# A change to a kernel

A Trainium2 kernel in Tile. Each change is traced through the code before it is run; then its result is given, and at the end why.

## The inputs

From the reference program:

~~~python
kernel_name = 'mk_cond_resid_d1_seqx_r2_324d77'
_drawn_inputs = setup_inputs
def setup_inputs(seed: int=0):
    np.random.seed(seed)
    _w = jnp.asarray
    def _rec_inputs():
        import jax
        import jax.numpy as jnp
        _rk = jax.random.key(seed)
        x = 7.22e-05 + 1 * jax.random.normal(jax.random.fold_in(_rk, 1), (16, 512, 1024), jnp.float32)
        _lenS = 512 - jax.random.randint(jax.random.fold_in(_rk, 7), (16,), 0, max(1, 512 // 4) + 1, jnp.int32)
        _lenS2 = 512 - jax.random.randint(jax.random.fold_in(_rk, 8), (16,), 0, max(1, 512 // 4) + 1, jnp.int32)
        cond_2048 = jax.random.bernoulli(jax.random.fold_in(_rk, 11), 0.5063, (16, 1024)).astype(jnp.float32)
        return (x, cond_2048)
    x, cond_2048 = _rec_inputs()
    def _L0_cond_setup():
        import jax, jax.numpy as jnp
        import numpy as np
        NH = 8
        NEG = -1e+30
        key = jax.random.key(seed)
        k1, k2, k3, k4 = jax.random.split(key, 4)
        B, D, T = (4, 512, 1024)
        x = jax.random.normal(k1, (B, D, T), dtype=jnp.float32)
        mask = jax.random.randint(k2, (B, T), 0, 2).astype(jnp.float32)
        lim = float(np.sqrt(6.0 / (D + D)))
        Wq = jax.random.uniform(k3, (D, D), dtype=jnp.float32, minval=-lim, maxval=lim)
        Wo = jax.random.uniform(k4, (D, D), dtype=jnp.float32, minval=-lim, maxval=lim)
        return {'x': x, 'mask': mask, 'Wq': Wq, 'Wo': Wo}
    _L0_cond_all = _L0_cond_setup()
    _L0_cond_in = {k: v for k, v in _L0_cond_all.items() if k in ('Wq', 'Wo')}
    del _L0_cond_all
    return {'x': x, 'cond_2048': cond_2048, 'L0_cond_Wq': _L0_cond_in['Wq'], 'L0_cond_Wo': _L0_cond_in['Wo']}
def setup_inputs(seed=0):
    import zlib
    import numpy as np
    out = dict(_drawn_inputs(seed))
    spreads = {}
    factors = {}
    for name, (base, spread) in spreads.items():
        noise = np.random.default_rng([zlib.crc32(name.encode()), seed]).standard_normal(out[name].shape)
        drawn = base * np.exp(spread * noise) if base else spread * noise
        out[name] = jnp.asarray(drawn.astype(out[name].dtype))
    for name, factor in factors.items():
        out[name] = (out[name] * factor).astype(out[name].dtype)
    return out
~~~

## The kernel

This version passes the check below. Parts that the changes do not touch are left out, as marked.

~~~python
from contextlib import ExitStack, contextmanager
import numpy as np
import concourse.bacc as bacc
import concourse.bass as bass
import concourse.tile as tile
from concourse import mybir
from concourse.bass_utils import run_bass_kernel_spmd
from concourse.masks import make_identity
F32 = mybir.dt.float32
F32R = mybir.dt.float32r
F16 = mybir.dt.float16
I32 = mybir.dt.int32
AF = mybir.ActivationFunctionType
ALU = mybir.AluOpType
AX = mybir.AxisListType
PS = bass.MemoryType.PSUM
P = 128
D = 512
T = 1024
H = 8
DK = 64
NP = H // 2
DC = D // P
TB = T // P
SCALE = 0.125
NEG = -1.0e30
C = 544
CT = C - 512
CQ = C + 2
HG = H // 2
NB = TB + 1
NMIN = 384
MMAX = 60.0
MMIN = 2.0 ** -13
SX = 256.0
SW = 4096.0
XMAX = 32768.0
WMAX = 16384.0
HPO = 300
FIRST = {544: 40, 528: 54, 512: 0}
class Fast:
    def __init__(self, ctx, tc, x, x_nat, mask_t, wq_t, wo_t, out):
# ... lines 43 to 47 left out
        pool = lambda name, bufs, **k: ctx.enter_context(tc.tile_pool(name=name, bufs=bufs, **k))
        self.const = pool("const", 1)
        self.one = pool("one", 1)
# ... lines 51 to 53 left out
        self.ps_0 = self.begun.enter_context(tc.tile_pool(name="ps_0", bufs=2, space=PS))
        self.ps_w = self.begun.enter_context(tc.tile_pool(name="ps_w", bufs=1, space=PS))
        self.context_out, self.left, self.read = None, [], []
        self.main = lambda: pool("ps_s", 1, space=PS).tile([P, 6, 512], F32, tag="s", name="pss")
# ... lines 58 to 66 left out
    def sb(self, shape, dt, tag, bufs=1):
        return self.one.tile(shape, dt, tag=tag, bufs=bufs, name=tag)
    def pm(self, shape):
        return self.ps_m.tile(shape, F32, tag="m", name="pm")
    def setup(self, mask_t):
        nc, const = self.nc, self.const
        B = self.B
        fixed = self.fixed = lambda name, shape, dt=F32: const.tile(shape, dt, name=name)
# ... lines 75 to 82 left out
        def iota(name, shape, pattern, base=0, mult=0, dt=F32):
            t = fixed(name, shape, dt)
            nc.gpsimd.iota(t, pattern=pattern, base=base, channel_multiplier=mult,
                           allow_small_or_imprecise_dtypes=True)
            return t
# ... lines 88 to 102 left out
        for a in sorted(set(self.wide)):
            k = self.wide.index(a)
            nc.gpsimd.memset(self.cap[:, k:k + self.wide.count(a)], float(a))
        self.later16 = fixed("later16", [P, B - 2, TB], F16)
# ... lines 107 to 132 left out
    def load(self, name, c, half=None, after=None):
        if name not in self.w:
            self.w[name] = tuple(self.fixed("w" + name + k, [P, DC, D], F16) for k in "hl")
        cols = slice(0, D) if half is None else slice(half * D // 2, (half + 1) * D // 2)
        raw = self.sb([P, D], F32, "xa", 13)[:, cols]
        self.once(self.nc.sync.dma_start(out=raw, in_=self.src[name][c * P:(c + 1) * P, cols]), after)
        self.raw[name, c, half] = raw, cols
    def split(self, name, c, half=None):
        nc = self.nc
        raw, cols = self.raw[name, c, half]
        hi, lo = (w[:, c, cols] for w in self.w[name])
        nc.scalar.activation(hi, raw, AF.Copy, scale=SW)
        nc.vector.scalar_tensor_tensor(lo, raw, SW, hi, ALU.mult, ALU.subtract)
# ... lines 146 to 159 left out
        at = self.at16
# ... lines 161 to 167 left out
    def permute(self):
        nc, B = self.nc, self.B - 2
        at, mh = self.at16, self.later16
        each = self.sb([P, B, TB, B], F16, "ch", 2)
        nc.vector.tensor_tensor(each, at.unsqueeze(2).broadcast_to([P, B, TB, B]),
                                mh.rearrange("p b j -> p j b").unsqueeze(1).broadcast_to([P, B, TB, B]), ALU.mult)
        with nc.allow_low_precision(reason="one of the terms is 0 or 1, the others are 0"):
            nc.vector.tensor_reduce(self.later16, each, AX.X, ALU.add)
    def active(self, b0, b1):
        nc = self.nc
        if b0:
            mh = self.later16[:, b0 - 2:b1 - 2]
            self.act = mh, mh
            return
        B = b1 - b0
        mb = self.sb([P, B, TB], F32, "sc", 3)
        nc.vector.tensor_scalar(mb, self.mt[:, b0:b1], 0.5, None, ALU.is_gt)
        mh = self.sb([P, B, TB], F16, "mh")
        nc.vector.tensor_copy(mh, mb)
        self.act = mb, mh
    def slots(self, b0, b1):
        nc = self.nc
        B = b1 - b0
        NC = B * TB
# ... lines 192 to 205 left out
        slot = self.sb([P, NC], F32, "sc", 3)
# ... lines 207 to 226 left out
    def facts(self, b0, b1):
        self.facts_sums(b0, b1)
        self.facts_end(b0, b1)
    def facts_sums(self, b0, b1):
        nc = self.nc
        B = b1 - b0
# ... lines 233 to 249 left out
    def facts_end(self, b0, b1):
        nc = self.nc
        B = b1 - b0
        ok = self.ok[:, b0:b1]
        t = self.sb([P, B], F32, "sc", 3)
        pe = self.pm([P, B])
        nc.tensor.matmul(pe, lhsT=self.on16, rhs=self.whole_masks, start=True, stop=True)
        nc.vector.tensor_scalar(t, pe, float(T), None, ALU.is_equal)
        nc.vector.tensor_tensor(ok, ok, t, ALU.mult)
    def hot(self, b):
        nc = self.nc
        ol = self.st[b]["ol"] = self.sb([P, TB, P], F16, "tmp", 2)
        lo = self.lo[:, b]
        nc.vector.tensor_tensor(ol, self.io128.unsqueeze(1).broadcast_to([P, TB, P]),
                                lo.unsqueeze(2).broadcast_to([P, TB, P]), ALU.is_equal)
    def index(self, b):
# ... lines 266 to 273 left out
        i = s["at"] = nc.vector.tensor_scalar(s["idx"], pi, base, None, ALU.add).ins
        with self.behind(i):
# ... lines 276 to 281 left out
            A = s["A"] = self.wide[b]
# ... lines 283 to 287 left out
    def behind(self, *ins):
        with ExitStack() as st:
            for i in ins:
                st.enter_context(self.tc.issue_after(i))
            yield
    def once(self, dma, after):
        if after is not None:
            self.tc.add_manual_dep(dma.ins, after.name,
                                   mybir.DependencyInfo(mybir.DependencyClass.Sync, mybir.DependencyReason.DATA),
                                   reason="other transfers come first")
    def warm(self, n):
        t = self.ps_w.tile([P, P], F32, tag="av", name="warm")
        with self.behind(self.pe):
            for _ in range(n):
                self.nc.tensor.matmul(t, lhsT=self.on16, rhs=self.on16, start=True, stop=True)
    def needs(self, i, *others):
        for o in others:
            self.tc.add_manual_dep(i, o.name, mybir.DependencyInfo(mybir.DependencyClass.Sync, mybir.DependencyReason.DATA),
                                   reason="the same banks")
    def other_banks(self, i, *others):
        for o in others:
            self.tc.declare_no_dep(i, o, reason="other banks")
    def post(self, transfer, before=None, urgent=True):
        if self.paced:
            (self.urgent if urgent else self.spare).append([before, transfer])
        else:
            if before:
                before()
            transfer()
    def later(self, f):
        if self.paced:
            self.soon.append(f)
        else:
            f()
    def issue(self):
        line = self.urgent or self.spare
        if line:
            before, transfer = line.pop(0)
            if before:
                before()
            transfer()
        if self.spare and self.spare[0][0]:
            self.spare[0][0]()
            self.spare[0][0] = None
    def rows(self, idx, tile):
        n = idx.shape[0]
        with self.behind(*self.pool):
            dma = self.nc.gpsimd.indirect_dma_start(out=tile[:n], out_offset=None, in_=self.x,
                                                    in_offset=bass.IndirectOffsetOnAxis(ap=idx, axis=0))
        self.once(dma, self.beat)
        self.pool = [dma.ins]
        return tile
    def gather(self, b, j):
        self.post(lambda: self.gather_now(b, j))
    def gather_now(self, b, j):
        s = self.st[b]
        if j < 4:
            s["xa"].append(self.rows(s["idx"][:, j:j + 1], self.sb([P, D], F32, "xa", 13)))
        else:
            s["xt"] = self.rows(s["idx"][:s["A"] - 512, 4:5], self.sb([P, D], F32, "xt"))
    def start(self, b):
        s = self.st[b] = {"xa": [], "xx": [], "v": [], "c": [], "nm": [], "corr": [], "xm": []}
        s["ms2"] = self.sb([P, 2 * DC], F32, "ms2", 2)
    def load_half(self, b, k, after=None):
        c, h = k // 2, k % 2
        t = self.sb([P, T // 2], F32, *((("xm", 2), ("ub", 3), ("xi", 8), ("xi", 8))[k // 2 if b < 2 else 0]))
        self.once(self.nc.sync.dma_start(out=t, in_=self.x_nat[b, c * P:(c + 1) * P, h * T // 2:(h + 1) * T // 2]), after)
        self.st[b]["xm"].append(t)
    def sum_half(self, b, k):
        s = self.st[b]
        with self.behind(*self.exp):
            self.nc.scalar.activation(s["xm"][k], s["xm"][k], AF.Copy, accum_out=s["ms2"][:, k:k + 1])
    def load_all(self, b, c, after=None):
        if c == 0:
            self.st[b]["row"] = self.nc.values_load(self.first_row[0:1, b - 2:b - 1], engines=[mybir.EngineType.SP], min_val=0,
                                                    max_val=self.B - 1, skip_runtime_bounds_check_because="a rank's batch is one of all")
        t = self.sb([P, T], F32, "xm", 2)
        src = self.x_nat[bass.ds(self.st[b]["row"], 1), c * P:(c + 1) * P, :].rearrange("o p t -> (o p) t")
        self.once(self.nc.sync.dma_start(out=t, in_=src), after)
        self.st[b]["xm"].append(t)
    def xsplit(self, dst, src, scaled=False):
        nc = self.nc
        with self.tc.high_priority(offset=HPO):
            if scaled:
                nc.vector.tensor_copy(self.xh[dst], src)
                self.xs = nc.vector.tensor_tensor(self.xl[dst], src, self.xh[dst], ALU.subtract).ins
            else:
                nc.scalar.activation(self.xh[dst], src, AF.Copy, scale=SX)
                self.xs = nc.vector.scalar_tensor_tensor(self.xl[dst], src, SX, self.xh[dst], ALU.mult, ALU.subtract).ins
    def range_x(self, b, c):
        nc, s = self.nc, self.st[b]
        if c == 0:
            s["top4"] = self.sb([P, DC], F32, "top4", 2)
        nc.vector.tensor_reduce(s["top4"][:, c:c + 1], self.xh[:, c, :s["A"] + 1], AX.X, ALU.max, apply_absolute_value=True)
        if c == DC - 1:
            nc.vector.tensor_reduce(self.big[:, b:b + 1], s["top4"], AX.X, ALU.max)
    def range_w(self, name, c):
        k = self.B + DC * "qo".index(name) + c
        self.nc.vector.tensor_reduce(self.big[:, k:k + 1], self.w[name][0][:, c, :], AX.X, ALU.max, apply_absolute_value=True)
    def ranges(self):
        nc, B = self.nc, self.B
        ok = self.sb([P, B + 2 * DC], F16, "okr")
        nc.vector.tensor_scalar(ok[:, :B], self.big[:, :B], XMAX, None, ALU.is_le)
        nc.vector.tensor_scalar(ok[:, B:], self.big[:, B:], WMAX, None, ALU.is_le)
        pe = self.pm([P, B + 2 * DC])
        nc.tensor.matmul(pe, lhsT=self.on16, rhs=ok, start=True, stop=True)
        least = self.sb([P, 1], F32, "okl")
        nc.vector.tensor_reduce(least, pe, AX.X, ALU.min)
        nc.vector.tensor_scalar(least, least, float(P), None, ALU.is_equal)
        nc.vector.tensor_scalar(self.ok, self.ok, least, None, ALU.mult)
    def xt(self, b, k):
        nc, s = self.nc, self.st[b]
        A = s["A"]
        n = P if k < 4 else A - 512
        if n:
            x = s["xa"][k] if k < 4 else s["xt"]
            if b == 0:
                pt = self.ps_0.tile([P, 2, D], F32, tag="s", name="pss")[:, 0, :DC * n].rearrange("p (c n) -> p c n", c=DC)
# ... lines 406 to 423 left out
    def query(self, b, e, g):
# ... lines 425 to 427 left out
        A = s["A"]
# ... lines 429 to 437 left out
        with self.tc.high_priority(offset=HPO):
# ... lines 439 to 442 left out
    def qsplit(self, b, e):
        nc, s = self.nc, self.st[b]
        A = s["A"]
# ... lines 446 to 451 left out
        S = C if A > 512 else A
# ... lines 453 to 456 left out
        def spread():
            lo, up = slice(0, DK), slice(DK, P)
            nc.sync.dma_start(out=xx[lo, 0:2, :], in_=hl[lo, 0:2, :])
            nc.sync.dma_start(out=xx[up, 0:2, :], in_=hl[lo, 1:3, :])
            nc.sync.dma_start(out=xx[lo, 2:4, :], in_=hl[up, 0:2, :])
            self.last_xx = nc.sync.dma_start(out=xx[up, 2:4, :], in_=hl[up, 1:3, :]).ins
        self.later(spread)
        s["xx"].append(xx)
    def squares(self, v, dst, act=False, first=False):
        nc = self.nc
        sq = self.sb([P, H, DK], F32, "tmp", 2)[:, :v.shape[1]]
        if act:
            i = nc.scalar.activation(sq, v, AF.Square).ins
            if first:
                self.exp = [i]
        else:
            nc.vector.tensor_tensor(sq, v, v, ALU.mult)
        nc.vector.tensor_reduce(dst, sq, AX.X, ALU.add)
    def value(self, b, e):
        nc, s = self.nc, self.st[b]
        if e == 0:
            s["sd"] = self.sb([P, DC, H], F32, "sd")
        pv = self.pm([P, 4, P])
        for k in range(4):
            if b == 0:
                nc.tensor.transpose(pv[:, k, :], s["q"][:, e, k * P:(k + 1) * P], self.ident)
            else:
                for h in range(2):
                    nc.tensor.matmul(pv[:, k, h * DK:(h + 1) * DK], lhsT=s["xx"][e][:, 2 * h, k * P:(k + 1) * P],
                                     rhs=self.two, start=True, stop=True)
        v = self.sb([P, 4, P], F32, "v", 6)
        with self.tc.high_priority(offset=HPO):
            nc.scalar.copy(v, pv)
        s["v"].append(v)
        self.squares(v.rearrange("p k (h d) -> p (k h) d", h=2), s["sd"][:, e, :], e < 2 if b == 0 else e == 0, b == 0)
    def tail_copy(self, b, g):
        s = self.st[b]
        n = s["A"] - 512
        r = P // n
        self.nc.scalar.copy(self.qt.rearrange("p k r t -> p k (r t)").rearrange("p k (r t) -> p k r t", t=n),
                            s["q"][:, 2 * g:2 * g + 2, 512:512 + n].unsqueeze(2).broadcast_to([P, 2, r, n]))
# ... lines 498 to 519 left out
    def shift(self, b, g):
        self.peaks(b, g)
        self.top(b, g)
        self.bottom(b, g)
    def peaks(self, b, g):
        nc, s = self.nc, self.st[b]
        hs = slice(HG * g, HG * g + HG)
        sm = self.smcol[g][:, :HG]
        nc.vector.tensor_reduce(sm.rearrange("p (e h) -> p e h", h=2),
                                s["sd"][:, 2 * g:2 * g + 2, :].rearrange("p e (k h) -> p e h k", h=2), AX.X, ALU.max)
        if s["A"] > 512:
            nc.vector.tensor_tensor(sm, sm, s["sdt"][:, hs], ALU.max)
    def top(self, b, g):
        nc, s = self.nc, self.st[b]
        pt = self.pm([P, P])
        nc.tensor.transpose(pt, self.smcol[g], self.ident)
        m = s["m"] = self.sb([P, 1], F32, "m", 2)
        with self.tc.high_priority(offset=HPO):
            nc.vector.tensor_reduce(m, pt, AX.X, ALU.max)
# ... lines 539 to 542 left out
        s["at"] = nc.tensor.matmul(pb, lhsT=m.broadcast_to([P, P]), rhs=self.ident[:, :HG], start=True, stop=True).ins
        nm = self.sb([P, HG + 1], F32, "nm", 4)
        with self.tc.high_priority(offset=HPO):
# ... lines 546 to 560 left out
    def means(self, b):
        nc, s = self.nc, self.st[b]
        s["mq"] = self.sb([P, DC], F32, "mq", 3)
        nc.vector.tensor_scalar(s["mq"], s["q"][:, :, s["A"]], SX, None, ALU.mult)
    def tail_scores(self, b, p):
        nc, s = self.nc, self.st[b]
        A = s["A"]
        CH = A // 2
# ... lines 569 to 584 left out
            def spread():
                s["pt"] = self.sb([P, 2, C], F32R, "pt")[:, :, :A]
                half = slice(0, DK), slice(DK, P)
                for k in range(2):
                    nc.sync.dma_start(out=s["pt"][half[k], k, :].bitcast(F32), in_=hi[half[k]].bitcast(F32))
                    nc.sync.dma_start(out=s["pt"][half[1 - k], k, :].bitcast(F32), in_=lo[half[k]].bitcast(F32))
            self.later(spread)
    def scores(self, b, p, u):
        nc, s = self.nc, self.st[b]
        A = s["A"]
# ... lines 595 to 604 left out
        for j, (k, i, at) in enumerate(places):
# ... lines 606 to 640 left out
    def attend(self, b, p, after=None):
        nc, s = self.nc, self.st[b]
        A = s["A"]
        CH = A // 2
# ... lines 645 to 668 left out
    def recip(self, b, p):
        self.recip_sums(b, p)
        self.recip_rows(b, p)
# ... lines 672 to 687 left out
    def recip_rows(self, b, p):
# ... lines 689 to 692 left out
        with self.tc.high_priority(offset=HPO):
            nc.vector.tensor_copy(rr, pt[:10])
        rd = self.dram.tile([10, P], F32, tag="rd", name="rd")
        nc.sync.dma_start(out=rd, in_=rr)
        A = s["A"]
# ... lines 698 to 702 left out
    def norm(self, b, p):
# ... lines 704 to 719 left out
        A = s["A"]
# ... lines 721 to 732 left out
    def product(self, ch, cl, cols, po=None, es=range(DC)):
        nc = self.nc
        if po is None:
            po = self.pm([P, D])
        wh, wl = self.w["o"]
        for e in es:
            for k, (a, w) in enumerate(((ch, wh), (ch, wl), (cl, wh))):
                mm = nc.tensor.matmul(po[:cols.stop - cols.start], lhsT=a[:, e, cols], rhs=w[:, e, :],
                                      start=(e == 0 and k == 0), stop=(e == DC - 1 and k == 2))
                self.other_banks(mm.ins, *self.read)
        return po
    def plus(self, x, po):
        return self.nc.vector.scalar_tensor_tensor(x, po, 1.0 / (SX * SW), x, ALU.mult, ALU.add).ins
    def project(self, b, i, *part):
        s = self.st[b]
        po = self.product(s["ch"], s["cl"], slice(i * P, (i + 1) * P), *part)
        x = s["xa"][i]
        with self.tc.high_priority(offset=HPO):
            read = self.plus(x, po)
        if part and i:
            self.read.append(read)
        self.scatter(s["idx"][:, i:i + 1], x)
    def late(self, b, j, tag="xi", bufs=8):
        self.post(lambda: self.late_now(b, j, *(("xg", 1) if j == 4 else (tag, bufs))), urgent=j == 4)
    def late_now(self, b, j, tag, bufs):
        s = self.st[b]
        idx = s["tails"][:len(self.group[b]) * CT] if j == 4 else s["idx"][:P if j < 8 else T - self.kept[b] - 3 * P, j:j + 1]
        s.setdefault("xi", {})[j] = self.rows(idx, self.sb([P, D], F32, tag, bufs)), idx
# ... lines 761 to 765 left out
        po = self.product(*s["ct"], slice(0, m), *part)
        if m > n:
            us = self.sb([P, D], F32, "tmp", 2)
            nc.scalar.activation(us[n:m], po[n:m], AF.Copy, scale=1.0 / (SX * SW))
            self.spread(group, [us[k:k + 1, :] for k in range(n, m)])
        x, idx = s["xi"][4]
        self.plus(x[:n], po[:n])
        self.scatter(idx, x[:n])
    def project_means(self, b):
        nc = self.nc
        group = self.group[b]
        n = len(group)
        m = self.sb([P, 2, NP, n], F16, "um")
        for k, o in enumerate(group):
            mq = self.st[o]["mq"]
            nc.vector.tensor_copy(m[:, 0, :, k], mq)
            nc.vector.tensor_tensor(m[:, 1, :, k], mq, m[:, 0, :, k], ALU.subtract)
        po = self.product(m[:, 0], m[:, 1], slice(0, n))
        us = self.sb([P, D], F32, "tmp", 2)
        nc.scalar.activation(us[:n], po[:n], AF.Copy, scale=1.0 / (SX * SW))
        self.spread(group, [us[k:k + 1, :] for k in range(n)])
    def spread(self, group, rows):
        nc = self.nc
        ud = self.dram.tile([len(group), D], F32, tag="ud", name="ud")
        for k, row in enumerate(rows):
            nc.sync.dma_start(out=ud[k:k + 1, :], in_=row)
        for k, o in enumerate(group):
            ub = self.st[o]["ub"] = self.sb([P, D], F32, "ub", 3)
            nc.sync.dma_start(out=ub, in_=ud[k:k + 1, :].broadcast_to([P, D]))
    def rest(self, b, j):
        s = self.st[b]
        def add():
            x, idx = s["xi"][j]
            n = idx.shape[0]
            self.once(self.nc.vector.tensor_tensor(x[:n], x[:n], s["ub"][:n], ALU.add), self.beat)
        def leave():
            x, idx = s["xi"][j]
            self.scatter_now(idx, x[:idx.shape[0]])
        self.post(leave, add, False)
    def scatter(self, idx, x):
        self.post(lambda: self.scatter_now(idx, x))
    def scatter_now(self, idx, x):
        with self.behind(*(() if self.pool and self.pool[0] in self.scatters else self.pool)):
            dma = self.nc.gpsimd.indirect_dma_start(out=self.out, out_offset=bass.IndirectOffsetOnAxis(ap=idx, axis=0),
                                                    in_=x, in_offset=None)
        self.once(dma, self.beat)
        i = dma.ins
        self.tc.declare_no_dep(i, group="scatter", reason="the slots of all batches are different rows")
        self.tc.add_to_no_dep_group("scatter", i)
        self.scatters.append(i)
        self.pool = [i]
    def last(self, b):
        for f in self.soon:
            f()
        self.soon = []
        while self.urgent or self.spare:
            self.issue()
        self.paced = False
        s = self.st[b]
        pos = [self.pm([P, D])] + [self.ps[:, k, :] for k in range(3)]
        chunk = lambda i: slice(i * P, (i + 1) * P)
        self.recip_sums(b, 3)
        self.product(s["ch"], s["cl"], chunk(0), pos[0], range(3))
        self.recip_rows(b, 3)
        self.attend(b, 3)
        for i in range(1, 4):
            self.product(s["ch"], s["cl"], chunk(i), pos[i], range(3))
        self.norm(b, 3)
        self.read = []
        for i in range(4):
            self.project(b, i, pos[i], range(3, DC))
    def run(self, flag):
        B = self.B
        L = lambda f, *a: lambda: f(*a)
        S = [(p, i) for p in range(NP) for i in range(4)]
        S.insert(1, (0, None))
        S.insert(10, (1, None))
        N = len(S)
        def xt(n):
            return [(0.45, L(self.xt, n, c)) for c in range(4)] + [(0.25, L(self.xt, n, 4))]
        def query(n, e, g):
            u = [(1.37, L(self.query, n, e, g))]
            return u + [(0, L(self.qsplit, n, e))] if g else u
        def value(n, e):
            return [(0.45, L(self.value, n, e))]
        def project(o, *i):
            return [(2.6, L(self.project, o, k)) for k in i]
        self.group = {}
        ends = list(range(B - 3, -1, -3))[::-1] + [B - 1]
        tails, rests = {}, {}
        for i, e in enumerate(ends):
            g = list(range(ends[i - 1] + 1 if i else 0, e + 1))
            for k, b in enumerate(g):
                self.group[b] = g
                rests.setdefault(min(e + 1 + (k if e < B - 3 else k // 2), B - 1), []).append(b)
            tails[e + 1] = e
        for b in range(2):
            self.start(b)
        for c in range(DC):
            self.load("q", c, 0)
        self.active(0, 2)
        self.slots(0, 2)
        self.warm(36)
        self.hot(0)
        self.index(0)
        for j in range(5):
            self.gather(0, j)
        for k in range(2 * DC):
            self.load_half(0, k)
        for k in range(2 * DC):
            self.sum_half(0, k)
        with self.behind(self.st[0]["at"]):
            for c in range(DC):
                self.split("q", c, 0)
            with self.tc.high_priority(offset=HPO):
                self.order()
            self.setup2()
        self.warm(60)
        for k in range(3):
            self.xt(0, k)
            self.warm(8)
        for c in range(DC):
            self.load("q", c, 1, self.pe)
        def index1():
            with self.behind(self.last_xs):
                self.hot(1)
                self.index(1)
        g1 = [(0, L(self.gather, 1, j)) for j in range(5)]
        def rest1():
            with self.behind(self.last_xx):
                for k in range(DC, 2 * DC):
                    self.load_half(1, k)
        def shift0():
            with self.tc.high_priority(offset=HPO):
                self.shift(0, 0)
        first = query(0, 0, 0) + xt(0)[3:] + [(0, L(self.facts, 0, 2))] + query(0, 1, 0) + query(0, 0, 1)
        first += [(0, index1)] + value(0, 0) + g1[:1] + query(0, 1, 1)[:1] + g1[1:2]
        first += [(0, L(self.split, "q", c, 1)) for c in range(DC)]
        first += [(0, lambda k=k: self.load_half(1, k, self.last_xt)) for k in range(DC)] + [(0, rest1)]
        first += value(0, 1) + [(0, L(self.tail_copy, 0, 0)), (0, L(self.value_tail, 0, 0))] + query(0, 2, 0) + g1[2:3] + query(0, 2, 1)[:1] + g1[3:4]
        first += [(0, L(self.sum_half, 1, k)) for k in range(3)] + [(0, shift0)]
        for _, f in first:
            f()
        with self.behind(self.st[0]["top"]):
            for _, f in query(0, 1, 1)[1:] + query(0, 2, 1)[1:]:
                f()
        first_top = self.st[0]["top"]
        self.begun.close()
        self.ps = self.main()
        def apart(f, *a):
            def run():
                with self.behind(first_top):
                    f(*a)
            return run
        self.paced = True
        begin = g1[4:] + [(1.5, lambda: None)] + query(0, 3, 0) + value(0, 2) + query(0, 3, 1)
        begin += [(0, L(self.tail_copy, 0, 1)), (0, L(self.means, 0))] + xt(1)[:2] + value(0, 3)
        begin += [(0.25, L(self.value_tail, 0, 1))]
        begin += [(0, L(self.load, "o", c, None, first_top)) for c in range(DC)]
        begin += [(0, apart(self.range_x, 0, c)) for c in range(DC)] + [(0, apart(self.range_w, "q", c)) for c in range(DC)]
        groups = [(2, 4), (4, 8), (8, 11), (11, B - 2), (B - 2, B)]
        todo, carry = [], []
        if True:
            for b in range(B + 1):
                o, n = b - 1, b + 1
                if b == B:
                    self.last(o)
                    break
                free, sums, rows, third, tail, rest = {}, [], [], [], [], []
                if b:
                    sums, rows, third = [(0, L(self.recip_sums, o, 3))], [(0.1, L(self.recip_rows, o, 3))], [(0, L(self.norm, o, 3))]
                if n < B:
                    if b in tails:
                        free[0] = [L(self.late, o, 4)]
                        tail = [(2.6, L(self.project_tail, o))]
                    for x in rests.get(b, []):
                        free.setdefault(0, []).extend(L(self.late, x, j) for j in range(5, 9))
                        rest += [(0, L(self.rest, x, j)) for j in range(5, 9)]
                second = [(0, L(self.norm, o, 2))] if b else []
                P_ = (lambda *i: project(o, *i)) if b else (lambda *i: [])
                vt = lambda o, g: [(0.25, L(self.value_tail, o, g))] if self.wide[o] > 512 else []
                pk, tp, bt = ((lambda o, g, f=f, c=c: [(c, L(f, o, g))]) for f, c in ((self.peaks, 0), (self.top, 0.1), (self.bottom, 0.1)))
                new = [g for g in groups if b == g[0] - 2], [g for g in groups if b == g[0] - 1]
                if n < B:
                    q, x, v = (lambda e, g: query(n, e, g)), xt(n)[2 if b == 0 else 0:], (lambda e: [(0.25, L(self.value, n, e))])
                    tc, tv = ((lambda g, f=f, c=c: [(c, L(f, n, g))]) for f, c in ((self.tail_copy, 0), (self.value_tail, 0.25)))
                    rng = [(0, L(self.range_x, n, c)) for c in range(DC)]
                    ahead = b + 2 < B
                    hot, index = ([(c, L(f, b + 2))] if ahead else [] for f, c in ((self.hot, 0), (self.index, 0.2)))
                    take = [(0, L(self.gather, b + 2, j)) for j in range(5 if self.wide[b + 2] > 512 else 4)] if ahead else []
                    if self.wide[n] == 512:
                        tc = tv = lambda g: []
                    if b:
                        pre = [(0, L(self.active, *g)) for g in new[0]]
                        post = [(0.3, L(self.slots, *g)) for g in new[0]] + [(0, L(self.facts_sums, *g)) for g in new[1]]
                        end = [(0.1, L(self.facts_end, *g)) for g in new[1]]
                        plan = {(0, 0): sums + x[:2], (1, 1): carry, (2, 0): second + x[2:3], (2, 1): x[3:4] + vt(b, 1),
                                (3, 0): x[4:] + value(b, 3) + q(0, 0), (3, 1): pk(b, 1) + pre + q(0, 1),
                                (4, 0): rows + post + tp(b, 1), (4, 1): q(1, 0), (5, 1): bt(b, 1) + third,
                                (7, 0): q(1, 1) + tc(0), (7, 1): tail + P_(0), (8, 0): v(0) + tv(0) + end + rest + rng[:2],
                                (10, 1): P_(1), (11, 0): hot + rng[2:],
                                (12, 0): P_(2), (12, 1): q(2, 0) + index, (13, 0): v(1) + take,
                                (14, 1): pk(n, 0) + tp(n, 0), (16, 0): q(2, 1) + q(3, 0), (16, 1): bt(n, 0),
                                (17, 0): q(3, 1) + v(2) + tc(1) + [(0, L(self.means, n))]}
                        carry = P_(3)
                    else:
                        m = sums + x + pk(b, 1)
                        for g in new[0]:
                            m += [(0, apart(self.permute)), (0, L(self.active, *g))]
                        m += q(0, 0) + tp(b, 1) + bt(b, 1) + q(0, 1)
                        for g in new[0]:
                            m += [(0.3, L(self.slots, *g))]
                        m += hot + q(1, 0) + index + q(1, 1) + take
                        m += rng[:2] + tc(0) + v(0) + tv(0) + rng[2:] + q(2, 0) + v(1)
                        m += q(2, 1) + pk(n, 0) + tp(n, 0) + q(3, 0) + bt(n, 0)
                        m += q(3, 1) + v(2) + tc(1) + [(0, L(self.means, n))]
                    if b == 0:
                        k = next(k for k, (c, f) in enumerate(m) if f is index[0][1])
                        for c in range(DC):
                            m.insert(k + 1 + 3 * c, (0, L(self.split, "o", c)))
                else:
                    places = [("xi", 8), ("xa", 13)]
                    come = [[L(self.late, x, j, *places[k % 2]) for j in range(5, 9)] for k, x in enumerate(rests[b])]
                    leave = [[L(self.rest, x, j) for j in range(5, 9)] for x in rests[b]]
                    free[0] = come[0]
                    for c, l in zip(come[1:] + [[]], leave):
                        free[0] += c + l
                    plan = {(0, 0): sums, (0, 1): second, (1, 1): carry, (3, 0): value(b, 3) + pk(b, 1) + rows,
                            (3, 1): [(0, L(self.project_means, b))],
                            (4, 0): tp(b, 1), (5, 1): bt(b, 1) + third, (7, 0): P_(0), (11, 0): P_(1), (13, 0): [(0, self.ranges)],
                            (14, 1): P_(2), (16, 1): P_(3)}
                if b == 1:
                    plan[12, 1] += [(0, L(self.range_w, "o", c)) for c in range(DC)]
                if b == 0:
                    m = begin + m
                if b + 2 < B:
                    self.start(b + 2)
                    for c in range(DC):
                        at = 3 * c + (0 if b else 4)
                        free.setdefault(at, []).append(L(self.load_all, b + 2, c, None if b else first_top))
                        free.setdefault(at + 4, []).append(L(self.sum_half, b + 2, c))
                if b == 0:
                    for k in range(2 * DC):
                        free.setdefault(1 + k // 3, []).append(L(self.sum_half, 1, k))
                share = [(0, 0) if i is None else ((0, 0.3), (0.4, 0.4), (1.3, 1.3), (1.2, 1.2))[i] for _, i in S]
                unit = sum(c for c, _ in m) / sum(map(sum, share)) if b == 0 else 0
                done, goal, pos = 0.0, 0.0, 0
                def fill(st, half):
                    nonlocal done, goal, pos
                    if b:
                        for _, f in plan.get((st, half), []):
                            f()
                        return
                    part, end = share[st][half], st == N - 1 and half == 0
                    goal += part * unit
                    while pos < len(m) and (end or (part and done + m[pos][0] / 2 <= goal)):
                        m[pos][1]()
                        done += m[pos][0]
                        pos += 1
                for st, (p, i) in enumerate(S):
                    soon, self.soon = self.soon, []
                    for f in soon + free.get(st, []):
                        f()
                    if i is None:
                        if self.wide[b] > 512:
                            self.tail_scores(b, p)
                    elif i % 2 == 0:
                        self.scores(b, p, i // 2)
                    fill(st, 0)
                    if i == 0:
                        for f in todo:
                            f(self.last_xt if p == 0 and b + 1 < B else self.beat)
                        todo = []
                    for _ in range(1 + (i == 0) if b < B - 2 else -(-len(self.urgent + self.spare) // (N - st))):
                        self.issue()
                    fill(st, 1)
                    if i == 3:
                        todo.append(lambda after=None, b=b, p=p: self.attend(b, p, after))
                        if p < 3:
                            free.setdefault(st + 2, []).append(L(self.recip_sums, b, p))
                            free.setdefault(st + 3, []).append(L(self.recip_rows, b, p))
                            if p < 2 or b == B - 1:
                                free.setdefault(min(st + 7, N - 1), []).append(L(self.norm, b, p))
                self.st.pop(b - 4, None)
        bad = self.const.tile([1, 1], F32, name="bad")
        self.nc.vector.tensor_reduce(bad, self.ok[0:1, :], AX.X, ALU.add)
        self.nc.vector.tensor_scalar(flag, bad, -1.0, float(B), ALU.mult, ALU.add)
def general_batch(tc, pools, consts, b, x, mask, out):
    nc = tc.nc
    big, wrk, small, ps_s, ps_t, ps_o = pools
    ident, wq, wo = consts
    bs = bass.ds(b, 1)
    xt = big.tile([P, TB, D], F32, name="g_xt")
    nc.sync.dma_start(out=xt, in_=x[bs].rearrange("o (j p) d -> p (o j) d", p=P))
    cm = big.tile([P, T], F32, name="g_cm")
    nc.scalar.dma_start(out=cm, in_=mask[bs].broadcast_to([P, T]))
    rm = small.tile([P, TB], F32, name="g_rm")
    with nc.allow_non_contiguous_dma(reason="mask by token"):
        nc.scalar.dma_start(out=rm, in_=mask[bs].rearrange("o (j p) -> p (o j)", p=P))
    neg = big.tile([P, T], F32, name="g_neg")
    nc.vector.tensor_scalar(neg, cm, -1.0, -NEG, ALU.add, ALU.mult)
    xT = big.tile([P, DC, T], F32, name="g_xT")
    for c in range(DC):
        for g in range(2):
            pt = ps_t.tile([P, 4, P], F32, name="g_pt")
            for k in range(4):
                nc.tensor.transpose(pt[:, k, :], xt[:, 4 * g + k, c * P:(c + 1) * P], ident)
            nc.vector.tensor_copy(xT[:, c, g * 512:(g + 1) * 512], pt.rearrange("p k t -> p (k t)"))
    qT = big.tile([P, DC, T], F32, name="g_qT")
    for e in range(DC):
        for g in range(2):
            pq = ps_o.tile([P, 512], F32, name="g_po")
            for c in range(DC):
                nc.tensor.matmul(pq, lhsT=wq[:, c, e * P:(e + 1) * P], rhs=xT[:, c, g * 512:(g + 1) * 512],
                                 start=(c == 0), stop=(c == DC - 1))
            nc.scalar.copy(qT[:, e, g * 512:(g + 1) * 512], pq)
    v = big.tile([P, TB, D], F32, name="g_v")
    for j in range(TB):
        pt = ps_t.tile([P, 4, P], F32, name="g_pt")
        for e in range(DC):
            nc.tensor.transpose(pt[:, e, :], qT[:, e, j * P:(j + 1) * P], ident)
        nc.vector.tensor_copy(v[:, j, :], pt.rearrange("p k t -> p (k t)"))
    for i in range(TB):
        ctx = wrk.tile([P, D], F32, name="g_ctx")
        for h in range(H):
            r0, e = (h % 2) * DK, h // 2
            ps = ps_s.tile([P, T], F32, name="g_ps")
            for g in range(2):
                nc.tensor.matmul(ps[:, g * 512:(g + 1) * 512], lhsT=qT[r0:r0 + DK, e, i * P:(i + 1) * P],
                                 rhs=qT[r0:r0 + DK, e, g * 512:(g + 1) * 512], start=True, stop=True)
            lg = wrk.tile([P, T], F32, name="g_lg")
            nc.vector.scalar_tensor_tensor(lg, ps, SCALE, cm, ALU.mult, ALU.mult)
            nc.vector.tensor_tensor(lg, lg, neg, ALU.add)
            nc.vector.tensor_scalar(lg, lg, rm[:, i:i + 1], None, ALU.mult)
            mx = small.tile([P, 1], F32, name="g_mx")
            nc.vector.tensor_reduce(mx, lg, AX.X, ALU.max)
            nmx = small.tile([P, 1], F32, name="g_nmx")
            nc.vector.tensor_scalar(nmx, mx, -1.0, None, ALU.mult)
            z = small.tile([P, 1], F32, name="g_z")
            p = wrk.tile([P, T], F32, name="g_p")
            nc.scalar.activation(p, lg, AF.Exp, bias=nmx, scale=1.0, accum_out=z)
            rz = small.tile([P, 1], F32, name="g_rz")
            nc.vector.reciprocal(rz, z)
            pT = wrk.tile([P, TB, P], F32, name="g_pT")
            for g in range(2):
                pt = ps_t.tile([P, 4, P], F32, name="g_pt")
                for k in range(4):
                    nc.tensor.transpose(pt[:, k, :], p[:, (4 * g + k) * P:(4 * g + k + 1) * P], ident)
                nc.scalar.copy(pT[:, 4 * g:4 * g + 4, :], pt)
            pc = ps_o.tile([P, DK], F32, name="g_pc")
            for j in range(TB):
                nc.tensor.matmul(pc, lhsT=pT[:, j, :], rhs=v[:, j, h * DK:(h + 1) * DK],
                                 start=(j == 0), stop=(j == TB - 1))
            nc.vector.tensor_scalar(ctx[:, h * DK:(h + 1) * DK], pc, rz, None, ALU.mult)
        cT = wrk.tile([P, 4, P], F32, name="g_cT")
        pt = ps_t.tile([P, 4, P], F32, name="g_pt")
        for e in range(DC):
            nc.tensor.transpose(pt[:, e, :], ctx[:, e * P:(e + 1) * P], ident)
        nc.scalar.copy(cT, pt)
        po = ps_o.tile([P, 512], F32, name="g_po")
        for e in range(DC):
            nc.tensor.matmul(po, lhsT=cT[:, e, :], rhs=wo[:, e, :], start=(e == 0), stop=(e == DC - 1))
        ot = wrk.tile([P, D], F32, name="g_ot")
        nc.vector.tensor_tensor(ot, po, xt[:, i, :], ALU.add)
        nc.sync.dma_start(out=out[bs, i * P:(i + 1) * P, :].rearrange("o p d -> (o p) d"), in_=ot)
def general(tc, x, mask, wq_t, wo_t, out, B):
    nc = tc.nc
    xb = x.rearrange("(b t) d -> b t d", t=T)
    ob = out.rearrange("(b t) d -> b t d", t=T)
    with ExitStack() as c:
        pool = lambda name, bufs, **k: c.enter_context(tc.tile_pool(name=name, bufs=bufs, **k))
        k = pool("g_k", 1)
        pools = (pool("g_big", 1), pool("g_wrk", 2), pool("g_small", 4),
                 pool("g_pss", 1, space=PS), pool("g_pst", 2, space=PS), pool("g_pso", 2, space=PS))
        ident = k.tile([P, P], F32, name="g_ident")
        make_identity(nc, ident)
        wq = k.tile([P, DC, D], F32, name="g_wq")
        nc.sync.dma_start(out=wq, in_=wq_t.rearrange("(c p) e -> p c e", p=P))
        wo = k.tile([P, DC, D], F32, name="g_wo")
        nc.scalar.dma_start(out=wo, in_=wo_t.rearrange("(c p) e -> p c e", p=P))
        with tc.For_i(0, B, 1) as b:
            general_batch(tc, pools, (ident, wq, wo), b, xb, mask, ob)
def attention_kernel(tc, x, x_nat, mask_t, mask, wq_t, wo_t, out):
    nc = tc.nc
    B = x.shape[0] // T
    with tc.tile_pool(name="flag", bufs=1) as fp:
        flag = fp.tile([1, 1], I32, name="flag")
        with ExitStack() as ctx:
            fast = Fast(ctx, tc, x, x_nat, mask_t, wq_t, wo_t, out)
            fast.run(flag)
        bad = nc.values_load(flag, min_val=0, max_val=B)
        with tc.If(bad > 0):
            first = nc.vector.memset(flag, 0)
            for i in fast.scatters:
                tc.add_manual_dep(first.ins, i.name, mybir.DependencyInfo(mybir.DependencyClass.Sync, mybir.DependencyReason.DATA),
                                  reason="the rows are written again")
            general(tc, x, mask, wq_t, wo_t, out, B)
def arrays_of(x, cond_2048, L0_cond_Wq, L0_cond_Wo):
    B = x.shape[0]
    return {
        "x_in": np.ascontiguousarray(np.transpose(x, (0, 2, 1))).reshape(B * T, D),
        "x_nat_in": np.ascontiguousarray(x),
        "mask_t_in": np.ascontiguousarray(np.transpose(cond_2048.reshape(B, TB, P), (2, 0, 1))),
        "mask_in": np.ascontiguousarray(cond_2048),
        "wq_in": np.ascontiguousarray(np.transpose(L0_cond_Wq)),
        "wo_in": np.ascontiguousarray(np.transpose(L0_cond_Wo)),
    }
def kernel(x, cond_2048, L0_cond_Wq, L0_cond_Wo):
    nc = bacc.Bacc("TRN2", target_bir_lowering=False, num_devices=1, dynamic_dma_scratch_size=4096)
    arrays = arrays_of(x, cond_2048, L0_cond_Wq, L0_cond_Wo)
    aps = [nc.dram_tensor(n, a.shape, mybir.dt.from_np(a.dtype), kind="ExternalInput").ap() for n, a in arrays.items()]
    out = nc.dram_tensor("y_out", arrays["x_in"].shape, F32, kind="ExternalOutput").ap()
    with tile.TileContext(nc) as tc:
        attention_kernel(tc, *aps, out)
    r = run_bass_kernel_spmd(nc, [arrays], core_ids=[0])
    B, d, t = x.shape
    return np.ascontiguousarray(np.transpose(r.results[0]["y_out"].reshape(B, t, d), (0, 2, 1)))
~~~

## The check

Each version is built for the chip and then run in the instruction-level simulator with its race detector on. The run must end, and the outputs must be finite and agree with the reference within bounds. A version can fail by a data race, a semaphore race, a deadlock, NaN or inf, wrong values, a read of memory that it has not written, or a refusal by the build. The simulator fills memory that was never written with NaN and refuses most reads of bytes that still belong to an earlier tile. Tile gives a tile its slot at its first write; tiles of one tag take their slots in the order in which the code first writes them, while other ready work may be reordered; a deadlock over slots is found when the kernel is built.

## Change 1, to the kernel above

~~~diff
--- before.py
+++ after.py
@@ -963,9 +963,9 @@
                                 (3, 0): x[4:] + value(b, 3) + q(0, 0), (3, 1): pk(b, 1) + pre + q(0, 1),
                                 (4, 0): rows + post + tp(b, 1), (4, 1): q(1, 0), (5, 1): bt(b, 1) + third,
                                 (7, 0): q(1, 1) + tc(0), (7, 1): tail + P_(0), (8, 0): v(0) + tv(0) + end + rest + rng[:2],
-                                (10, 1): P_(1), (11, 0): hot + rng[2:],
-                                (12, 0): P_(2), (12, 1): q(2, 0) + index, (13, 0): v(1) + take,
-                                (14, 1): pk(n, 0) + tp(n, 0), (16, 0): q(2, 1) + q(3, 0), (16, 1): bt(n, 0),
+                                (10, 1): hot + q(2, 0), (11, 0): rng[2:],
+                                (12, 0): P_(1), (12, 1): index + v(1), (13, 0): take + q(2, 1),
+                                (14, 1): pk(n, 0) + tp(n, 0), (16, 0): P_(2) + q(3, 0), (16, 1): bt(n, 0),
                                 (17, 0): q(3, 1) + v(2) + tc(1) + [(0, L(self.means, n))]}
                         carry = P_(3)
                     else:
~~~

### Trace

1. One hunk, in the `plan` used for b ≥ 1 with n < B.
   - (10,1): `P_(1)` becomes `hot + q(2, 0)` (tag "tmp", PSUM of the query).
   - (11,0): `hot` leaves and `rng[2:]` stays.
   - (12,0): `P_(2)` becomes `P_(1)` (tag "xa", a scatter on the Pool queue).
   - (12,1): `q(2, 0) + index` becomes `index + v(1)` (tags "v", "tmp").
   - (13,0): `v(1) + take` becomes `take + q(2, 1)` (gathers into "xa").
   - (16,0): `q(2, 1)` is replaced by `P_(2)`, ahead of `q(3, 0)`.

2. Key check. `plan[12, 1] += ...` for b == 1 needs key (12,1), which still exists. All listed calls remain once each: hot, index, v(1), take, P_(1), P_(2), q(2,0), q(2,1). Nothing is lost or doubled.

3. Does "tmp" (2 slots) suffer from the earlier `hot`? `ol` is held from `hot` to `index`. In program order the new stretch between them holds q(2,0), `rng[2:]` and P_(1), plus the `free` entries of steps 11 and 12. `project` takes no "tmp", and `range_x` takes "top4". `v(1)`, whose `squares` writes "tmp", comes after `index`. The left-out bodies of query and norm cannot be read, but query already ran between `hot` and `index`. No fault shows here.

4. Do `pk(n, 0)` and `tp(n, 0)` at (14,1) still have their inputs? `peaks` reads `s["sd"][:, 0:2, :]`, written by v(0) at (8,0) and v(1), now at (12,1). v(1) reads `s["xx"][1]`, appended by q(1,1) at (7,0), whose spread goes through `later` and runs at step 8. Closed by those lines. Likewise q(2,1) at 13 follows q(2,0) at 10, and v(2) at 17 follows both.

5. Can `take` still get its "xa" slots? The gathers write `self.sb([P, D], F32, "xa", 13)`, so there are 13 slots. `project` adds into `s["xa"][i]` and its scatter reads that tile, so each tile lives until its own scatter. Try b = 1: o = 0, n = 2, gathered batch 3. Batch 0 enters with four tiles live (carry from b = 0 is empty); batches 1 and 2 hold four each, all needed later by `project`. That makes 12. The raw weight tiles were consumed by `split` during b = 0.

6. Old order as a count: P_(0), P_(1), P_(2) all precede `take`. Live then: one of batch 0, four, four, and four new ones: 13, an exact fit.

7. New order. S has 18 entries: 12 is (2,2), 13 is (2,3), 14 is (3,0), 15 is (3,1), 16 is (3,2). P_(0) is at 7 and P_(1) at 12. `take` at (13,0) posts four or five gathers to `urgent`; P_(2) at (16,0) posts scatter(0,2) after them. `issue` does `line.pop(0)`, so the list is first in, first out whatever the backlog. With `1 + (i == 0)` issues per step and no backlog: gather 0 at 13, gathers 1 and 2 at 14, gather 3 at 15. Scatter(0,2) follows, after gather 4 if `self.wide[3] > 512`.

8. Slots at gather 3: batch 0 holds tiles 2 and 3; batch 1 four; batch 2 four; batch 3 tiles 0, 1, 2. The sum is 2 + 4 + 4 + 3 = 13. Gather 3 needs a fourteenth and must await the release of batch 0's tile 2 or tile 3.

9. Could the scheduler simply run project(0,2) and its scatter first? The matmuls and `plus` may move, but the scatter may not. `rows` ends with `self.pool = [dma.ins]`, and `scatter_now` wraps itself in `self.behind(...)` over `self.pool` unless its head is a scatter. The head here is gather 3, or gather 4, itself placed behind gather 3 by `with self.behind(*self.pool)`. Both are Pool-queue DMAs, so the issue edge applies. Scatter(0,2) therefore comes after gather 3.

10. Could tile 3 free the slot instead? P_(3) is the carry, run at (1,1) of b = 2, and its scatter joins the same Pool chain later still. No spare "xa" release remains: batches 1 and 2 are projected in later turns.

11. The cycle: gather(3,3) awaits a slot, the slot awaits scatter(0,2) or a later scatter, and those are issued behind gather(3,3). It does not depend on timing, since both orders are fixed by the code. The same shape recurs at b = 2 with o = 1, and onward while b + 2 < B.

12. Weighing: the dependences of steps 3 and 4 hold as far as printed. The slot cycle is certain on every schedule and is met while slots are assigned, before any simulated value exists. The forecast is a deadlock over tag "xa", found by the build.

Verdict before the run: it deadlocks (chance of passing: 4 in 100).

### Result

The version deadlocked.

~~~text
DeadlockException: Deadlock detected!
Tile xa_2345 (needed by I-2348, InstDMACopy from kernel.py::335) is waiting for a slot of tag 'xa' (without tag= or offset=, a tile's tag is its name) of pool 'one' (bufs=13); all of that tag's slots are held by xa_1354, xa_1423, xa_1427, xa_1457, xa_2265, xa_2319, xa_2323, xa_233, xa_237, xa_561, xa_580, xa_645, xa_664.
Tile cth_3118 (needed by I-3120, InstTensorCopy from kernel.py::718) is waiting for a slot of tag 'cth' (without tag= or offset=, a tile's tag is its name) of pool 'one' (bufs=1); all of that tag's slots are held by cth_1178.
Tile xm_3452 (needed by I-3453, InstDMACopy from kernel.py::366) is waiting for a slot of tag 'xm' (without tag= or offset=, a tile's tag is its name) of pool 'one' (bufs=2); all of that tag's slots are held by xm_2870, xm_3008.
If the tiles on a line above must be live at the same time, raise bufs= for their tag or give some of them another tag.
  line 1178, in kernel: with tile.TileContext(nc) as tc:
~~~

## Trying a fix

Steps 7 to 11 found this fault. Tile xa_2345, needed by I-2348, is gather 3 of step 8, and the thirteen named holders are its 2 + 4 + 4 + 3 tiles. The waits of cth_3118 and xm_3452 likely follow from it. Scatter(0,2) must precede gather 3.

~~~diff
--- before.py
+++ after.py
@@ -965,6 +965,6 @@
                                 (7, 0): q(1, 1) + tc(0), (7, 1): tail + P_(0), (8, 0): v(0) + tv(0) + end + rest + rng[:2],
                                 (10, 1): hot + q(2, 0), (11, 0): rng[2:],
-                                (12, 0): P_(1), (12, 1): index + v(1), (13, 0): take + q(2, 1),
-                                (14, 1): pk(n, 0) + tp(n, 0), (16, 0): P_(2) + q(3, 0), (16, 1): bt(n, 0),
+                                (12, 0): P_(1), (12, 1): index + v(1), (13, 0): P_(2) + take + q(2, 1),
+                                (14, 1): pk(n, 0) + tp(n, 0), (16, 0): q(3, 0), (16, 1): bt(n, 0),
                                 (17, 0): q(3, 1) + v(2) + tc(1) + [(0, L(self.means, n))]}
                         carry = P_(3)
~~~

`P_(2)` now posts its scatter ahead of every gather of `take`, so gather 3 finds 1 + 4 + 4 + 3 = 12 live tiles and takes the thirteenth slot. Without backlog the gathers go out at steps 14 to 17, before `xt` reads them. The moved query and value calls stay. A tag in the left-out `norm` or `qsplit` could still clash, but the message names none, so a pass is likely. Chance of passing: 88 in 100.

The patched version passed the check.

The pass confirms the cure: scatter(0,2) leaves ahead of gather 3 within thirteen slots, though on no chip. "the message names none" is false: it names "cth" at line 718, inside `norm`'s left-out lines; a guess there remained. Given up is `P_(2)` at (16,0): it now stands at (13,0), also ahead of gathers 0 to 2, which did not need it.

## Why change 1 failed

The deciding rule comes from the code: `rows` and `scatter_now` place a Pool transfer that follows a gather behind that gather. A scatter that frees a slot must therefore not be placed behind the gather that needs this slot. `issue` keeps the order of posting within `urgent`, the list that takes these gathers and scatters. In the original kernel `P_(1)` and `P_(2)` both stood before `take`, and that order protected these lines.

On a chip. The build stops while the instructions are being ordered, so no program exists and nothing reaches a chip.

The trace in hindsight. The forecast was right and by the real cause. Steps 8 and 9 decided it: the fourteenth tile, and the scatter held behind the gather.

Step 3 is incomplete where it says the stretch "holds q(2,0), `rng[2:]` and P_(1), plus the `free` entries". It also holds the `spread` that `tail_scores` of step 10 hands to `later`, which runs at step 11, `scores` at step 12, where S is (2,2) and `i % 2 == 0`, and whatever `issue` emits. The original had that `scores` call between `hot` and `index` too, and the patched version keeps the early `hot` and passes, so no "tmp" fault shows. Step 3 also leaned on unseen query and norm bodies.

Step 5 is wrong where it puts the `split` of all raw weight tiles in b = 0: those of "q" are split before the loop over b, and only those of "o" in b = 0. The count is not changed by it. Recounted, the 13 in steps 6 and 8 and the step indices of step 7 hold.

To carry over. When a reorder moves gathers ahead of the work that frees a shared tag, count live tiles at every issue, and check whether the transfer that frees a slot is chained on the same queue behind the gather that needs it.
